# A change to a kernel

A Trainium2 kernel in raw Bass. Each change is traced through the code before it is run; then its result is given, and at the end why.

## The inputs

From the reference program:

~~~python
kernel_name = 'mk_xattn_ffn_d1_seqx_r8_6b2e9e'
~~~

The reference program's inputs, by name, type and shape:

~~~text
x: float32 [32, 128, 128]
ctx_1024: float32 [32, 128, 128]
L0_xattn_Wq: float32 [128, 128]
L0_xattn_bq: float32 [128]
L0_xattn_Wk: float32 [128, 128]
L0_xattn_bk: float32 [128]
L0_xattn_Wv: float32 [128, 128]
L0_xattn_bv: float32 [128]
L0_xattn_Wo: float32 [128, 128]
L0_xattn_bo: float32 [128]
L0_ffn_wqkv: float32 [2, 128, 1536]
L0_ffn_q_scale: float32 [2, 64]
L0_ffn_k_scale: float32 [2, 64]
L0_ffn_wo: float32 [2, 512, 128]
L0_ffn_ln_g: float32 [2, 128]
L0_ffn_ln_b: float32 [2, 128]
L0_ffn_w1: float32 [2, 128, 682]
L0_ffn_b1: float32 [2, 682]
L0_ffn_w2: float32 [2, 341, 128]
L0_ffn_b2: float32 [2, 128]
~~~

## The kernel

This version passes the check below. Parts that the changes do not touch are left out, as marked.

~~~python
from contextlib import ExitStack
import concourse.bass as bass
from concourse import mybir
fp32 = mybir.dt.float32
bf16 = mybir.dt.bfloat16
ALU = mybir.AluOpType
ACT = mybir.ActivationFunctionType
AX = mybir.AxisListType
LEAD = 4
class Signal:
    def __init__(self, sem, per):
        self.sem, self.per = sem, per
def after(signal, g, k=None):
    return (g + LEAD) * signal.per + (signal.per if k is None else k)
def pipeline(eng, step, count, lags):
    head = lags + lags % 2
    for t in range(head):
        step(t, t % 2, lambda lag, t=t: lag <= t)
    with eng.Fori(head // 2, count // 2) as pair:
        step(2 * pair, 0, lambda lag: True)
        step(2 * pair + 1, 1, lambda lag: True)
    for t in range(count, count + lags):
        step(t, t % 2, lambda lag, t=t: t - lag < count)
def build(nc, ins, out):
    x, ctx_in = ins["x"], ins["ctx_1024"]
    NS, T, D = x.shape
    HX, DX = 16, 8
    HL, DL = 8, 64
    LAYERS = ins["L0_ffn_wqkv"].shape[0]
    INNER = HL * DL
    HID = ins["L0_ffn_w2"].shape[1]
    NJ = (HID + 127) // 128
    REST = HID - 128 * (NJ - 1)
    CH = 4
    EPS = 1e-5
    SCALE_X = float(DX) ** -0.5
    SCALE_L = 8.0
    NG, GW, SLOTS = HX // 2, 2 * DX, 6
# ... lines 39 to 45 stand in the diff
            return ctx.enter_context(nc.sbuf_tensor(name, shape, dt))
        def signal(name, per=1):
            return Signal(ctx.enter_context(nc.semaphore(name)), per)
        x_all = sb("x_all", [128, NS, D])
        y_all = sb("y_all", [128, NS, D])
        ident = sb("ident", [128, 128])
        identb = sb("identb", [128, 128], bf16)
        shiftm = sb("shiftm", [128, 128])
        bandm = sb("bandm", [128, CH * 128], bf16)
        ropex = sb("ropex", [128, 2, DX])
        ropel = sb("ropel", [128, 4, DL])
        scales = sb("scales", [128, 4, DL])
        tab = sb("tab", [128, 4, DL])
        gmask = sb("gmask", [128, 2])
        selin = sb("selin", [3 * HX, HX])
        sel = sb("sel", [3 * HX, HX, 128], bf16)
        nhalf = sb("nhalf", [128, 2 * HL])
        wx_in = sb("wx_in", [128, 4, D])
        wx = sb("wx", [128, 4, D])
        biasx = sb("biasx", [128, 3 * D])
        box = sb("box", [128, D])
        wqkv = sb("wqkv", [128, 3 * INNER])
        wol = sb("wol", [128, INNER // 128, D])
        w1 = sb("w1", [128, 2 * HID])
# ... lines 70 to 109 left out
        oT = sb("oT", [128, INNER])
# ... lines 111 to 113 left out
        ps = ctx.enter_context(nc.psum_tensor("ps", [128, 8, 512], fp32))
        S = lambda n: ctx.enter_context(nc.semaphore(n))
# ... lines 116 to 132 left out
        l_yb, l_ht, l_htc = signal("l_yb"), signal("l_ht"), signal("l_htc", 2)
        l_qk, l_vp = signal("l_qk"), signal("l_vp")
        l_raw, l_sq, l_v, l_ss, l_ssc, l_rn = (signal(n) for n in ("l_raw", "l_sq", "l_v", "l_ss", "l_ssc", "l_rn"))
        l_t2, l_t1, l_add, l_rot = signal("l_t2", 2), signal("l_t1"), signal("l_add"), signal("l_rot")
        l_qkt, l_qktc = signal("l_qkt"), signal("l_qktc")
        l_s, l_max, l_sub, l_exp, l_pt, l_ptc, l_pv, l_rsum, l_o = (
            signal(n, HL // CH) for n in ("l_s", "l_max", "l_sub", "l_exp", "l_pt", "l_ptc", "l_pv", "l_rsum", "l_o"))
        l_ot, l_otc, l_wo = signal("l_ot"), signal("l_otc"), signal("l_wo")
        y_attn = signal("y_attn")
        f_yb, f_sh, f_stat, f_mv, f_ve, f_rstd = (signal(n) for n in ("f_yb", "f_sh", "f_stat", "f_mv", "f_ve", "f_rstd"))
        f_norm, f_t, f_tc, f_w1 = signal("f_norm", 2), signal("f_t"), signal("f_tc"), signal("f_w1", 2)
# ... lines 144 to 161 left out
        def _(eng):
# ... lines 163 to 170 left out
            def load(t, p):
                eng.dma_start(x_all[:, bass.ds(t, 1), :], x[bass.ds(t, 1), :, :].rearrange("s t d -> t s d"))\
                   .then_inc(x_in[p], 16)
                eng.dma_start(ctxb[:, p:p + 1, :], ctx_in[bass.ds(t, 1), :, :].rearrange("s t d -> t s d"))\
# ... lines 175 to 177 left out
            with eng.Fori(1, NS // 2) as pair:
# ... lines 179 to 187 left out
            with eng.Fori(0, LAYERS) as layer:
                def of(name):
                    return ins["L0_ffn_" + name][bass.ds(layer, 1)]
                eng.wait_ge(l_qk.sem, after(l_qk, layer * NS - 1))
                settle(eng)
                eng.wait_ge(l_vp.sem, after(l_vp, layer * NS - 1))
                settle(eng)
                eng.wait_ge(l_wo.sem, after(l_wo, layer * NS - 1))
                settle(eng)
                eng.wait_ge(l_t1.sem, after(l_t1, layer * NS - 1))
                settle(eng)
                eng.dma_start(wqkv[:, :], of("wqkv").rearrange("a d n -> d (a n)")).then_inc(wl_in, 16)
                eng.dma_start(wol[:, :, :], of("wo").rearrange("a (c p) n -> p (a c) n", p=128)).then_inc(wl_in, 16)
# ... lines 201 to 206 left out
                eng.wait_ge(f_w1.sem, after(f_w1, layer * NS - 1))
                settle(eng)
                eng.wait_ge(f_w2.sem, after(f_w2, layer * NS - 1))
                settle(eng)
                eng.wait_ge(f_hid.sem, after(f_hid, layer * NS - 1))
                settle(eng)
                eng.wait_ge(f_tc.sem, after(f_tc, layer * NS - 1))
# ... lines 214 to 229 left out
            n = NS // OUT_CHUNKS
# ... lines 231 to 236 left out
        def _(eng):
# ... lines 238 to 241 left out
            for i in range(4):
                mm = eng.transpose(ps[:, 0, i * 128:(i + 1) * 128], wx_in[:, i, :], ident[:, :])
            mm.then_inc(setup_t, 1)
            eng.wait_ge(setup_e, 1)
            eng.wait_ge(setup_v, N_SETUP)
            def step_x(t, p, active):
# ... lines 248 to 260 left out
                def project_out():
                    g = t - X_OUT
                    bank1_read()
                    eng.wait_ge(x_o.sem, after(x_o, g))
                    eng.matmul(ps[:, 1, 384:512], oT[:, 0:128], wx[:, 3, :], start=True, stop=True)\
                       .then_inc(x_wo.sem, 1)
# ... lines 267 to 273 left out
                def project_qk():
                    g, b = t - X_PROJ, (p - X_PROJ) % 2
                    eng.wait_ge(x_trc.sem, after(x_trc, g))
                    eng.matmul(ps[:, 1, 0:128], hT[:, b, 0, :], wx[:, 0, :], start=True, stop=True)
                    eng.matmul(ps[:, 1, 128:256], hT[:, b, 1, :], wx[:, 1, :], start=True, stop=True)\
                       .then_inc(x_proj.sem, 1)
                def parts_T(i):
# ... lines 281 to 283 left out
                    for n in range(4):
                        mm = eng.matmul(ps[0:KG, 2 + i % 2, n * 128:(n + 1) * 128],
                                        parts[:, b, i // 2, (i % 2) * 4 + n, :, :].rearrange("p s d -> p (s d)"),
                                        identb[:, :], start=True, stop=True)
                    mm.then_inc(x_qkt.sem, 1)
                def scores(c):
# ... lines 290 to 292 left out
                    for n in range(2):
                        mm = eng.matmul(ps[:, 4 + c % 2, n * 256:(n + 1) * 256], qx[:, b, 2 * c + n, :],
                                        kx[:, b, 2 * c + n, :, :].rearrange("p a b -> p (a b)"), start=True, stop=True)
                    mm.then_inc(x_s.sem, 1)
# ... lines 297 to 347 left out
                    parts_T(1)
                if active(X_WEIGH):
                    scores_T(4)
                if active(X_PARTS):
                    project_v()
                if active(X_OUT):
                    project_out()
                if active(X_PROJ):
                    project_in()
                if active(X_PARTS):
                    parts_T(2)
                    parts_T(3)
                if active(X_WEIGH):
                    scores_T(5)
                if active(X_SCORE):
                    maxima_T()
                if active(X_PROJ):
                    project_qk()
            pipeline(eng, step_x, NS, X_Y)
            with eng.Fori(0, LAYERS) as layer:
                base = layer * NS
                def step_l(t, p, active):
                    def tokens_T():
# ... lines 371 to 376 stand in the diff
                        eng.wait_ge(l_htc.sem, after(l_htc, g))
                        eng.wait_ge(l_sq.sem, after(l_sq, g - 1))
                        for c in range(2):
                            mm = eng.matmul(ps[:, 1 + c, :], hT[:, b, 0, :], wqkv[:, c * INNER:(c + 1) * INNER],
                                            start=True, stop=True)
                        mm.then_inc(l_qk.sem, 1)
                    def project_v():
# ... lines 384 to 389 stand in the diff
                        g, b = base + t - L_SCORE, (p - L_SCORE) % 2
                        eng.wait_ge(l_rot.sem, after(l_rot, g))
                        eng.wait_ge(l_sub.sem, after(l_sub, g - 1))
                        for i in range(2 * INNER // 128):
                            mm = eng.transpose(ps[:, 4 + i // 4, (i % 4) * 128:(i % 4 + 1) * 128],
                                               rot[:, b, i * 128:(i + 1) * 128], ident[:, :])
                        mm.then_inc(l_qkt.sem, 1)
                    def scores():
                        g, b = base + t - L_SCORE, (p - L_SCORE) % 2
                        eng.wait_ge(l_qktc.sem, after(l_qktc, g))
                        for c in range(2):
                            eng.matmul(ps[:, 4 + c, :], identb[:, :], bandm[:, :], start=True, stop=True)
                        for h in range(HL):
                            r, c, s = DL * (h % 2), h % 2, h // 2
                            q = qkT[r:r + DL, b, s * 128:(s + 1) * 128]
                            k = qkT[r:r + DL, b, INNER + s * 128:INNER + (s + 1) * 128]
                            mm = eng.matmul(ps[:, 4 + c, s * 128:(s + 1) * 128], q, k,
                                            start=False, stop=True, skip_group_check=True)
                            if s == CH - 1:
                                mm.then_inc(l_s.sem, 1)
# ... lines 410 to 419 stand in the diff
                        mm.then_inc(l_pt.sem, 1)
                    def weigh(c):
                        g, b = base + t - L_WEIGH, (p - L_WEIGH) % 2
                        eng.wait_ge(l_ptc.sem, after(l_ptc, g, c + 1))
                        if c == 0:
                            eng.wait_ge(l_v.sem, after(l_v, g))
                        for s in range(CH):
                            mm = eng.matmul(ps[:, 6 + c, s * (DL + 1):(s + 1) * (DL + 1)],
# ... lines 428 to 470 stand in the diff
                        eng.wait_ge(f_yb.sem, after(f_yb, g))
                        eng.wait_ge(f_norm.sem, after(f_norm, g - 2))
                        eng.matmul(ps[:, 5 * b, 0:D // 2], shiftm[:, :], yb[:, b, D // 2:D], start=True, stop=True)\
                           .then_inc(f_sh.sem, 1)
                    def tokens_T():
                        g, b = base + t - F_NORM, (p - F_NORM) % 2
                        eng.wait_ge(f_norm.sem, after(f_norm, g))
                        eng.wait_ge(f_tc.sem, after(f_tc, g - 1))
                        eng.transpose(ps[:, 1, 0:128], xn[:, b, :], ident[:, :]).then_inc(f_t.sem, 1)
                    def expand():
                        g, b = base + t - F_UP, (p - F_UP) % 2
                        eng.wait_ge(f_tc.sem, after(f_tc, g))
                        eng.wait_ge(f_hid.sem, after(f_hid, g - 2))
                        for half, bank in ((1, 3 + 4 * b), (0, 2 + 4 * b)):
                            for j in range(NJ):
                                lo = half * HID + 128 * j
                                mm = eng.matmul(ps[0:rows(j), bank, j * 128:(j + 1) * 128],
                                                w1[:, lo:lo + rows(j)], hT[:, b, 0, :], start=True, stop=True)
                            mm.then_inc(f_w1.sem, 1)
                    def contract():
                        g, b = base + t - F_DOWN, (p - F_DOWN) % 2
                        eng.wait_ge(f_hid.sem, after(f_hid, g))
                        eng.wait_ge(y_in.sem, after(y_in, g + NS - 1))
                        for j in range(NJ):
                            k = rows(j) + (j == NJ - 1)
                            mm = eng.matmul(ps[:, 4, 0:128], hid[0:k, b, j, :], w2[0:k, j, :],
                                            start=(j == 0), stop=(j == NJ - 1))
                        mm.then_inc(f_w2.sem, 1)
                    if active(F_STAT):
                        shift()
                    if active(F_UP):
                        expand()
                    if active(F_DOWN):
                        contract()
# ... lines 505 to 510 stand in the diff
            begin(eng, x_trc, x_hi, x_qkc, x_toptc, x_exp, x_pvc, l_htc, l_raw, l_sq, l_v, l_qktc, l_exp, l_ptc, l_otc,
                  f_tc, f_gate)
            eng.wait_ge(setup_t, 1)
            eng.activation(wx[:, :, :].rearrange("p a b -> p (a b)"), ps[:, 0, :], ACT.Copy).then_inc(setup_e, 1)
            def step_x(t, p, active):
                def tokens_T():
                    g, b = t - X_PROJ, (p - X_PROJ) % 2
                    eng.wait_ge(x_tr.sem, after(x_tr, g))
                    eng.wait_ge(x_proj.sem, after(x_proj, g - 2))
                    eng.wait_ge(x_vproj.sem, after(x_vproj, g - 2))
                    eng.activation(hT[:, b, :, :].rearrange("p a b -> p (a b)"), ps[:, 1, 0:256], ACT.Copy)\
                       .then_inc(x_trc.sem, 1)
                def high_parts(i):
                    g, b = t - X_ROT, (p - X_ROT) % 2
                    eng.wait_ge(x_rot.sem, after(x_rot, g))
                    eng.wait_ge(x_qkt.sem, after(x_qkt, g - 2))
                    eng.activation(parts[:, b, i, :, HIGH[i], :],
                                   bc(rot[:, b, i * D:(i + 1) * D].rearrange("p (g d) -> p g d", d=GW).unsqueeze(2),
                                      [128, NG, 3, GW]), ACT.Copy).then_inc(x_hi.sem, 1)
                def parts_T(i, lag=X_PARTS):
                    g, b = t - lag, (p - lag) % 2
                    eng.wait_ge(x_qkt.sem, after(x_qkt, g, i + 1))
                    eng.wait_ge(x_st.sem, after(x_st, g - 2))
                    src = ps[0:KG, 2 + i % 2, :].rearrange("p (g t) -> p g t", t=128)
                    if i < 2:
                        eng.activation(qx[:, b, 4 * i:4 * i + 4, :], src, ACT.Copy).then_inc(x_qkc.sem, 1)
                    else:
                        n = 4 * (i - 2)
                        eng.activation(kx[:, b, n:n + 4, 0, :], src, ACT.Copy, scale=gmask[0:KG, 0:1])
                        eng.activation(kx[:, b, n:n + 4, 1, :], src, ACT.Copy, scale=gmask[0:KG, 1:2])\
                           .then_inc(x_qkc.sem, 1)
                def maxima_T():
# ... lines 543 to 545 left out
                    eng.activation(topT[:, :], ps[0:3 * HX, 0, 0:128], ACT.Copy).then_inc(x_toptc.sem, 1)
# ... lines 547 to 552 left out
                def outputs():
# ... lines 554 to 556 left out
                    for s in range(2):
                        own, other = slice(64 * s, 64 * (s + 1)), slice(64 * (1 - s), 64 * (2 - s))
                        for i, part in enumerate((own, other)):
                            eng.activation(ox[own, i, :], ps[part, 7, s * 128:(s + 1) * 128], ACT.Copy)\
# ... lines 561 to 576 left out
                if active(X_PROJ):
                    tokens_T()
# ... lines 579 to 584 left out
            pipeline(eng, step_x, NS, X_Y)
            with eng.Fori(0, LAYERS) as layer:
                base = layer * NS
                def step_l(t, p, active):
                    def tokens_T():
                        g, b = base + t - L_PROJ, (p - L_PROJ) % 2
                        eng.wait_ge(l_ht.sem, after(l_ht, g))
                        eng.wait_ge(l_vp.sem, after(l_vp, g - 2))
                        H = D // 2
                        eng.activation(hT[0:H, b, 0, :], ps[0:H, 0, 0:128], ACT.Copy).then_inc(l_htc.sem, 1)
                        eng.activation(hT[H:D, b, 0, 1:128], ps[H:D, 0, 0:127], ACT.Copy).then_inc(l_htc.sem, 1)
                    def prob_T(c):
                        g = base + t - L_WEIGH
                        eng.wait_ge(l_pt.sem, after(l_pt, g, c + 1))
                        eng.wait_ge(l_pv.sem, after(l_pv, g - 1, c + 1))
                        eng.activation(probT[:, c * CH:(c + 1) * CH, :].rearrange("p a b -> p (a b)"),
                                       ps[:, 6 + c, :], ACT.Copy).then_inc(l_ptc.sem, 1)
                    def raw_qk():
                        g, b = base + t - L_PROJ, (p - L_PROJ) % 2
                        eng.wait_ge(l_qk.sem, after(l_qk, g))
                        eng.wait_ge(l_t1.sem, after(l_t1, g - 2))
                        eng.wait_ge(l_t2.sem, after(l_t2, g - 2))
                        eng.activation(raw[:, b, :, :].rearrange("p a b -> p (a b)"),
                                       ps[:, 1:3, :].rearrange("p a b -> p (a b)"), ACT.Copy).then_inc(l_raw.sem, 1)
                    def square_qk():
                        g = base + t - L_PROJ
                        eng.wait_ge(l_ss.sem, after(l_ss, g - 1))
                        eng.activation(sq[:, :], ps[:, 1:3, :].rearrange("p a b -> p (a b)"), ACT.Square)\
                           .then_inc(l_sq.sem, 1)
                    def value():
                        g, b = base + t - L_ROT, (p - L_ROT) % 2
                        eng.wait_ge(l_vp.sem, after(l_vp, g))
                        eng.wait_ge(l_pv.sem, after(l_pv, g - 2))
                        eng.activation(vl[:, b, :, 0:DL], ps[:, 3, :].rearrange("p (h d) -> p h d", d=DL), ACT.Copy)\
                           .then_inc(l_v.sem, 1)
                    def qk_T():
                        g, b = base + t - L_SCORE, (p - L_SCORE) % 2
                        eng.wait_ge(l_qkt.sem, after(l_qkt, g))
                        eng.wait_ge(l_s.sem, after(l_s, g - 2))
                        eng.activation(qkT[:, b, :], ps[:, 4:6, :].rearrange("p a b -> p (a b)"), ACT.Copy)\
                           .then_inc(l_qktc.sem, 1)
                    def exps(c):
                        g, b = base + t - L_SCORE, (p - L_SCORE) % 2
                        eng.wait_ge(l_sub.sem, after(l_sub, g, c + 1))
# ... lines 629 to 658 stand in the diff
                        eng.wait_ge(f_t.sem, after(f_t, g))
                        eng.wait_ge(f_w1.sem, after(f_w1, g - 2))
                        eng.activation(hT[:, b, 0, :], ps[:, 1, 0:128], ACT.Identity, scale=lgb[:, 0:1],
                                       bias=lgb[:, 1:2]).then_inc(f_tc.sem, 1)
                    def gates():
                        g, b = base + t - F_UP, (p - F_UP) % 2
                        eng.wait_ge(f_w1.sem, after(f_w1, g, 1))
                        eng.wait_ge(f_hid.sem, after(f_hid, g - 2))
                        for j in range(NJ):
                            eng.activation(gate[0:rows(j), b, j, :], ps[0:rows(j), 3 + 4 * b, j * 128:(j + 1) * 128],
                                           ACT.Gelu, bias=b1[0:rows(j), 1, j:j + 1]).then_inc(f_gate.sem, 1)
                    if active(F_UP):
                        gates()
                    if active(F_NORM):
                        tokens_T()
                eng.wait_ge(wf_in, (layer + 1) * (16 * N_WF_IN))
                pipeline(eng, step_f, NS, F_DOWN)
        @block.vector
        def _(eng):
            begin(eng, x_stat, x_mv, x_ve, x_norm, x_bias, x_v, x_rot, x_rest, x_mid, x_lo, x_max, x_rsum, x_o, x_res,
                  x_stat2, x_mv2, x_ve2, y_in, l_ss, l_t1, l_add, l_rot, l_max, l_sub, l_rsum, l_o, y_attn,
                  f_stat, f_mv, f_ve, f_norm, f_hid)
            eng.memset(nhalf[:, :], -0.5).then_inc(setup_v, 1)
# ... lines 682 to 690 left out
            eng.tensor_copy(sel[:, :, :], bc(selin[:, :].unsqueeze(2), [3 * HX, HX, 128])).then_inc(setup_v, 1)
            eng.tensor_copy(bandm[:, :].rearrange("p (a b) -> p a b", a=CH),
                            bc(sq[:, 0:128].unsqueeze(1), [128, CH, 128])).then_inc(setup_v, 1)
            eng.wait_ge(setup_v, N_SETUP)
            def step_x(t, p, active):
                def stats(k):
                    g, b = t - X_STAT, (p - X_STAT) % 2
                    if k == 0:
                        eng.wait_ge(x_in[b], 8 * (g - b + 2))
                        settle(eng)
                        eng.bn_stats(st[:, b, 0, :], x_all[:, bass.ds(t, 1), :]).then_inc(x_stat.sem, 1)
# ... lines 702 to 705 left out
                    if k == 2:
                        eng.wait_ge(x_mv.sem, after(x_mv, g))
                        eng.wait_ge(x_rstd.sem, after(x_rstd, g - 2))
                        eng.tensor_scalar(ve[:, b, :], mv[:, b, 1:2], EPS, None, ALU.add).then_inc(x_ve.sem, 1)
                def normalise():
# ... lines 711 to 713 left out
                    eng.tensor_scalar(xn[:, b, :].unsqueeze(1), x_all[:, bass.ds(g, 1), :], mv[:, b, 0:1],
# ... lines 715 to 720 left out
                def bias_qk():
# ... lines 722 to 724 left out
                    eng.tensor_tensor(raw[:, 0, 0, 0:256], ps[:, 1, 0:256], biasx[:, 0:256], ALU.add)\
                       .then_inc(x_bias.sem, 1)
                def bias_v():
# ... lines 728 to 731 left out
                    for s in range(2):
                        lo = 64 * s
                        eng.tensor_tensor(vdiag[:, b, s, :, lo:lo + DX],
                                          ps[:, 1, 256 + lo:320 + lo].rearrange("p (h d) -> p h d", d=DX),
                                          biasx[:, 256 + lo:320 + lo].rearrange("p (h d) -> p h d", d=DX), ALU.add)\
                           .then_inc(x_v.sem, 1)
                def rotate():
# ... lines 739 to 741 left out
                    eng.tensor_tensor(rot[:, b, 0:256], t1[:, b, 0, 0:256], t2[:, b, 0, 0:256], ALU.add)\
# ... lines 743 to 750 left out
                def middle_parts(i):
                    g, b = t - X_ROT, (p - X_ROT) % 2
                    eng.wait_ge(x_rest.sem, after(x_rest, g))
                    eng.tensor_copy(parts[:, b, i, :, MID[i], :],
                                    bc(rest[:, i * D:(i + 1) * D].rearrange("p (g d) -> p g d", d=GW).unsqueeze(2),
# ... lines 756 to 775 left out
                def o_norm():
# ... lines 777 to 779 left out
                    eng.tensor_tensor(oT[:, 0:128], ox[:, 0, :], rsx[:, :], ALU.mult).then_inc(x_o.sem, 1)
                def residual():
                    g = t - X_OUT
                    bank1_written()
                    eng.wait_ge(x_wo.sem, after(x_wo, g))
                    eng.wait_ge(x_bo.sem, after(x_bo, g))
                    xi = x_all[:, bass.ds(g, 1), :]
                    eng.tensor_tensor(xi, ps[:, 1, 384:512].unsqueeze(1), xi, ALU.add).then_inc(x_res.sem, 1)
                def stats2(k):
                    g, b = t - X_Y, (p - X_Y) % 2
                    if k == 0:
                        eng.wait_ge(x_res.sem, after(x_res, g))
                        settle(eng)
                        eng.bn_stats(st2[:, b, :], x_all[:, bass.ds(g, 1), :]).then_inc(x_stat2.sem, 1)
# ... lines 794 to 797 left out
                    if k == 2:
                        eng.wait_ge(x_mv2.sem, after(x_mv2, g))
                        eng.wait_ge(x_rstd2.sem, after(x_rstd2, g - 2))
                        eng.tensor_scalar(ve2[:, b, :], mv2[:, b, 1:2], EPS, None, ALU.add).then_inc(x_ve2.sem, 1)
                def normalise_y():
                    g, b = t - X_Y, (p - X_Y) % 2
                    eng.wait_ge(x_rstd2.sem, after(x_rstd2, g))
                    eng.tensor_scalar(y_all[:, bass.ds(g, 1), :], x_all[:, bass.ds(g, 1), :],
# ... lines 806 to 847 left out
                if active(X_OUT):
                    residual()
            pipeline(eng, step_x, NS, X_Y)
            with eng.Fori(0, LAYERS) as layer:
                base = layer * NS
# ... lines 853 to 858 left out
                def step_l(t, p, active):
                    flat = t1[:, 0, :, :].rearrange("p a b -> p (a b)")
                    def cosines():
                        g, b = base + t - L_ROT, (p - L_ROT) % 2
                        eng.wait_ge(l_raw.sem, after(l_raw, g))
                        eng.wait_ge(l_rot.sem, after(l_rot, g - 1))
                        eng.tensor_tensor(t1[:, 0, :, :].rearrange("p a (h d) -> p a h d", d=DL),
                                          raw[:, b, :, :].rearrange("p a (h d) -> p a h d", d=DL),
                                          bc(tab[:, 0:4:2, :].unsqueeze(2), [128, 2, HL, DL]), ALU.mult)\
                           .then_inc(l_t1.sem, 1)
                    def squares():
                        g, b = base + t - L_ROT, (p - L_ROT) % 2
                        eng.wait_ge(l_sq.sem, after(l_sq, g))
                        eng.wait_ge(l_ssc.sem, after(l_ssc, g - 2))
                        eng.tensor_reduce(ss[:, b, :], sq[:, :].rearrange("p (h d) -> p h d", d=DL), AX.X, ALU.add)\
                           .then_inc(l_ss.sem, 1)
                    def add_sines():
                        g, b = base + t - L_ROT, (p - L_ROT) % 2
                        eng.wait_ge(l_t1.sem, after(l_t1, g))
                        eng.wait_ge(l_t2.sem, after(l_t2, g))
                        eng.tensor_tensor(flat, flat, t2[:, b, :, :].rearrange("p a b -> p (a b)"), ALU.add)\
                           .then_inc(l_add.sem, 1)
                    def unit_norm():
                        g, b = base + t - L_ROT, (p - L_ROT) % 2
                        eng.wait_ge(l_add.sem, after(l_add, g))
                        eng.wait_ge(l_rn.sem, after(l_rn, g))
                        eng.wait_ge(l_qkt.sem, after(l_qkt, g - 2))
                        eng.tensor_tensor(rot[:, b, :].rearrange("p (h d) -> p h d", d=DL),
                                          flat.rearrange("p (h d) -> p h d", d=DL),
                                          bc(rn[:, b, :].unsqueeze(2), [128, 2 * HL, DL]), ALU.mult)\
                           .then_inc(l_rot.sem, 1)
                    def maxima(c):
                        g, b = base + t - L_SCORE, (p - L_SCORE) % 2
                        eng.wait_ge(l_s.sem, after(l_s, g, c + 1))
                        eng.tensor_reduce(top[:, b, c * CH:(c + 1) * CH],
                                          ps[:, 4 + c, :].rearrange("p (h k) -> p h k", k=128), AX.X, ALU.max)\
                           .then_inc(l_max.sem, 1)
                    def subtract(c):
                        g, b = base + t - L_SCORE, (p - L_SCORE) % 2
                        eng.wait_ge(l_max.sem, after(l_max, g, c + 1))
                        eng.wait_ge(l_pt.sem, after(l_pt, g - 2, c + 1))
                        eng.tensor_tensor(prob[:, b, c * CH:(c + 1) * CH, :],
                                          ps[:, 4 + c, :].rearrange("p (h k) -> p h k", k=128),
                                          bc(top[:, b, c * CH:(c + 1) * CH].unsqueeze(2), [128, CH, 128]),
                                          ALU.subtract).then_inc(l_sub.sem, 1)
                    def inv_sums(c):
                        g = base + t - L_WEIGH
                        o = ps[:, 6 + c, 0:CH * (DL + 1)].rearrange("p (h d) -> p h d", d=DL + 1)
                        eng.wait_ge(l_pv.sem, after(l_pv, g, c + 1))
                        eng.reciprocal(rsum[:, c * CH:(c + 1) * CH].unsqueeze(2), o[:, :, DL:DL + 1])\
                           .then_inc(l_rsum.sem, 1)
                    def o_norm(c):
                        g = base + t - L_WEIGH
                        o = ps[:, 6 + c, 0:CH * (DL + 1)].rearrange("p (h d) -> p h d", d=DL + 1)
                        eng.wait_ge(l_rsum.sem, after(l_rsum, g, c + 1))
                        eng.wait_ge(l_ot.sem, after(l_ot, g - 1))
                        eng.tensor_tensor(o_sb[:, :].rearrange("p (s c d) -> p c s d", c=2, d=DL)[:, c, :, :],
                                          o[:, :, 0:DL],
# ... lines 917 to 931 stand in the diff
                        subtract(0)
                        subtract(1)
                    if active(L_WEIGH):
                        inv_sums(0)
# ... lines 936 to 946 stand in the diff
                        g, b = base + t - F_STAT, (p - F_STAT) % 2
                        if k == 0:
                            eng.wait_ge(f_sh.sem, after(f_sh, g))
                            settle(eng)
                            eng.bn_stats(st[:, b, 0, :], yb[:, b, 0:H])
                            eng.bn_stats(st[:, b, 1, :], ps[:, 5 * b, 0:H]).then_inc(f_stat.sem, 1)
                        if k == 1:
                            eng.wait_ge(f_stat.sem, after(f_stat, g))
                            settle(eng)
                            eng.bn_aggr(mv[:, b, :], st[:, b, :, :].rearrange("p a b -> p (a b)"))\
                               .then_inc(f_mv.sem, 1)
                        if k == 2:
                            eng.wait_ge(f_mv.sem, after(f_mv, g))
                            eng.wait_ge(f_rstd.sem, after(f_rstd, g - 2))
                            eng.tensor_scalar(ve[:, b, :], mv[:, b, 1:2], EPS, None, ALU.add).then_inc(f_ve.sem, 1)
                    def normalise():
                        g, b = base + t - F_NORM, (p - F_NORM) % 2
                        eng.wait_ge(f_rstd.sem, after(f_rstd, g))
                        eng.wait_ge(f_t.sem, after(f_t, g - 2))
                        eng.tensor_scalar(xn[:, b, 0:H], yb[:, b, 0:H], mv[:, b, 0:1], rstd[:, b, :],
                                          ALU.subtract, ALU.mult).then_inc(f_norm.sem, 1)
                        eng.tensor_scalar(xn[:, b, H:D], ps[:, 5 * b, 0:H], mv[:, b, 0:1], rstd[:, b, :],
                                          ALU.subtract, ALU.mult).then_inc(f_norm.sem, 1)
                    def gated(j):
# ... lines 971 to 976 left out
                        eng.scalar_tensor_tensor(hid[0:n, b, j, :], ps[0:n, 2 + 4 * b, j * 128:(j + 1) * 128],
                                                 b1[0:n, 0, j:j + 1], gate[0:n, b, j, :], ALU.add, ALU.mult)\
                           .then_inc(f_hid.sem, 1)
                    def residual():
                        g = base + t - F_DOWN
                        yi = y_all[:, bass.ds(t - F_DOWN, 1), :]
                        eng.wait_ge(f_w2.sem, after(f_w2, g))
                        eng.wait_ge(f_yb.sem, after(f_yb, g))
                        eng.tensor_tensor(yi, ps[:, 4, 0:128].unsqueeze(1), yi, ALU.add).then_inc(y_in.sem, 1)
# ... lines 986 to 995 left out
                    if active(F_DOWN):
                        residual()
                assert NJ == 3
                eng.wait_ge(wf_in, (layer + 1) * (16 * N_WF_IN))
                pipeline(eng, step_f, NS, F_DOWN)
            n = NS // 4
            eng.wait_ge(y_in.sem, after(y_in, (LAYERS + 1) * NS - 1))
            for c in range(4):
                part = x_all[:, c * n:(c + 1) * n, :]
                eng.tensor_tensor(part, part, y_all[:, c * n:(c + 1) * n, :], ALU.add).then_inc(out_add, 1)
        @block.gpsimd
        def _(eng):
# ... lines 1008 to 1010 left out
            def step_x(t, p, active):
# ... lines 1012 to 1042 left out
                def add_bo():
                    g = t - X_ROT
                    xi = x_all[:, bass.ds(g, 1), :]
                    eng.wait_ge(x_norm.sem, after(x_norm, g))
                    eng.tensor_tensor(xi, xi, box[:, :].unsqueeze(1), ALU.add).then_inc(x_bo.sem, 1)
# ... lines 1048 to 1062 left out
            pipeline(eng, step_x, NS, X_Y)
            with eng.Fori(0, LAYERS) as layer:
                base = layer * NS
                def step_l(t, p, active):
                    def copy_y():
                        g, b = base + t - L_PROJ, (p - L_PROJ) % 2
                        eng.wait_ge(y_in.sem, after(y_in, g))
                        eng.wait_ge(l_ht.sem, after(l_ht, g - 2))
                        settle(eng)
                        eng.tensor_copy(yb[:, b:b + 1, :], y_all[:, bass.ds(t - L_PROJ, 1), :]).then_inc(l_yb.sem, 1)
                    def rotary():
                        g, b = base + t - L_ROT, (p - L_ROT) % 2
                        H2 = DL // 2
                        eng.wait_ge(l_raw.sem, after(l_raw, g))
                        eng.wait_ge(l_add.sem, after(l_add, g - 2))
                        r = raw[:, b, :, :].rearrange("p a (h d) -> p a h d", d=DL)
                        w = t2[:, b, :, :].rearrange("p a (h d) -> p a h d", d=DL)
                        for dst, src in ((slice(0, H2), slice(H2, DL)), (slice(H2, DL), slice(0, H2))):
                            eng.tensor_tensor(w[:, :, :, dst], r[:, :, :, src],
                                              bc(tab[:, 1:4:2, dst].unsqueeze(2), [128, 2, HL, H2]), ALU.mult)\
                               .then_inc(l_t2.sem, 1)
                    def inv_norm():
                        g, b = base + t - L_ROT, (p - L_ROT) % 2
                        eng.wait_ge(l_ss.sem, after(l_ss, g))
                        settle(eng)
                        eng.tensor_scalar(ssc[:, :], ss[:, b, :], 1e-24, 1.0, ALU.max, ALU.mult).then_inc(l_ssc.sem, 1)
                        eng.wait_ge(l_ssc.sem, after(l_ssc, g))
                        eng.wait_ge(l_rot.sem, after(l_rot, g - 2))
                        eng.tensor_tensor(rn[:, b, :], ssc[:, :], nhalf[:, :], ALU.pow).then_inc(l_rn.sem, 1)
                    if active(L_PROJ):
                        copy_y()
                    if active(L_ROT):
# ... lines 1095 to 1101 stand in the diff
                        eng.wait_ge(y_attn.sem, after(y_attn, g))
                        eng.wait_ge(f_norm.sem, after(f_norm, g - 2))
                        eng.wait_ge(f_sh.sem, after(f_sh, g - 2))
                        settle(eng)
                        eng.tensor_copy(yb[:, b:b + 1, :], y_all[:, bass.ds(t - F_STAT, 1), :]).then_inc(f_yb.sem, 1)
                    def inv_std():
                        g, b = base + t - F_STAT, (p - F_STAT) % 2
                        eng.wait_ge(f_ve.sem, after(f_ve, g))
                        eng.wait_ge(f_norm.sem, after(f_norm, g - 2))
                        eng.tensor_tensor(rstd[:, b, :], ve[:, b, :], nhalf[:, 0:1], ALU.pow).then_inc(f_rstd.sem, 1)
                    if active(F_STAT):
                        copy_y()
                        inv_std()
                pipeline(eng, step_f, NS, F_DOWN)
_INS = ["x", "ctx_1024", "L0_xattn_Wq", "L0_xattn_bq", "L0_xattn_Wk", "L0_xattn_bk", "L0_xattn_Wv", "L0_xattn_bv",
        "L0_xattn_Wo", "L0_xattn_bo", "L0_ffn_wqkv", "L0_ffn_q_scale", "L0_ffn_k_scale", "L0_ffn_wo", "L0_ffn_ln_g",
        "L0_ffn_ln_b", "L0_ffn_w1", "L0_ffn_b1", "L0_ffn_w2", "L0_ffn_b2"]
def constants(T, DX, HX, DL):
    import numpy as np
    f = np.float32
    ident = np.eye(128, dtype=f)
    shift = np.eye(128, k=1, dtype=f)
    i, j = np.arange(T)[:, None], np.arange(T)[None, :]
    band = np.where((i < j) | (i > j + 64), f(-1e30), f(0))
# ... lines 1126 to 1135 left out
    base = (half + f(0.4 * DL)) / f(1.4 * DL)
# ... lines 1137 to 1159 left out
~~~

## The check

Each version is built for the chip and then run in the instruction-level simulator with its race detector on. The run must end, and the outputs must be finite and agree with the reference within bounds. A version can fail by a data race, a semaphore race, a deadlock, NaN or inf, wrong values, a read of memory that it has not written, or a refusal by the build. The simulator fills memory that was never written with NaN and refuses most reads of bytes that still belong to an earlier tile. The race detector takes semaphore waits and drains, with what follows from them, as order. Queue order serves between TensorE's matmuls and transposes, except in the row-tile case below; on another engine it does not order a compute instruction's write after an earlier compute instruction's read, whatever the distance. It also counts as data races, when nothing orders them, two engines on one PSUM bank and 32-partition quadrant, reads included; two matmuls from different row tiles of one tiling mode into one bank and quadrant; and two Pool instructions in which different Q7 cores both read or both write the same 16 partitions, the cores being counted from each operand's start partition. A wait on an engine's compute instruction covers its earlier compute instructions. Most reads of SBUF or PSUM bytes last written under another tensor's name are refused, padding included.

## Change 1, to the kernel above

~~~diff
--- before.py
+++ after.py
@@ -39,7 +39,7 @@
     KG = SLOTS * GW
     HIGH, MID, LOW = (slice(0, 3), slice(2, 5)), (slice(3, 6, 2), slice(0, 6, 5)), (4, 1)
     X_STAT, X_PROJ, X_ROT, X_PARTS, X_SCORE, X_WEIGH, X_OUT, X_Y = range(8)
-    L_PROJ, L_ROT, L_SCORE, L_WEIGH = range(4)
+    L_PROJ, L_ROT, L_SCORE, L_WEIGH, L_OUT = range(5)
     F_STAT, F_NORM, F_UP, F_DOWN = range(4)
     with ExitStack() as ctx:
         def sb(name, shape, dt=fp32):
@@ -371,6 +371,8 @@
                         g, b = base + t - L_PROJ, (p - L_PROJ) % 2
                         eng.wait_ge(l_yb.sem, after(l_yb, g))
                         eng.wait_ge(l_htc.sem, after(l_htc, g - 1))
+                        if active(L_OUT + 1):
+                            eng.wait_ge(y_attn.sem, after(y_attn, g - L_OUT - 1))
                         eng.transpose(ps[:, 0, 0:128], yb[:, b, :], ident[:, :]).then_inc(l_ht.sem, 1)
                     def project_qk():
                         g, b = base + t - L_PROJ, (p - L_PROJ) % 2
@@ -384,6 +386,7 @@
                         g, b = base + t - L_ROT, (p - L_ROT) % 2
                         eng.wait_ge(l_htc.sem, after(l_htc, g))
                         eng.wait_ge(l_v.sem, after(l_v, g - 1))
+                        eng.wait_ge(l_otc.sem, after(l_otc, g - 3))
                         eng.matmul(ps[:, 3, :], hT[:, b, 0, :], wqkv[:, 2 * INNER:3 * INNER],
                                    start=True, stop=True).then_inc(l_vp.sem, 1)
                     def qk_T():
@@ -410,10 +413,7 @@
                     def prob_T(c):
                         g, b = base + t - L_WEIGH, (p - L_WEIGH) % 2
                         eng.wait_ge(l_exp.sem, after(l_exp, g, c + 1))
-                        if c == 0:
-                            eng.wait_ge(l_otc.sem, after(l_otc, g - 1))
-                        else:
-                            eng.wait_ge(y_attn.sem, after(y_attn, g - 1))
+                        eng.wait_ge(l_o.sem, after(l_o, g - 1, c + 1))
                         for h in range(c * CH, (c + 1) * CH):
                             mm = eng.transpose(ps[:, 6 + c, (h % CH) * 128:(h % CH + 1) * 128],
                                                prob[:, b, h, :], ident[:, :])
@@ -428,43 +428,48 @@
                                             probT[:, c * CH + s, :], vl[:, b, 2 * s + c, :], start=True, stop=True)
                         mm.then_inc(l_pv.sem, 1)
                     def o_T():
-                        g = base + t - L_WEIGH
+                        g = base + t - L_OUT
                         eng.wait_ge(l_o.sem, after(l_o, g))
+                        if active(L_SCORE):
+                            eng.wait_ge(l_v.sem, after(l_v, g + 2))
                         for i in range(INNER // 128):
-                            mm = eng.transpose(ps[:, 6, i * 128:(i + 1) * 128],
+                            mm = eng.transpose(ps[:, 3, i * 128:(i + 1) * 128],
                                                o_sb[:, i * 128:(i + 1) * 128], ident[:, :])
                         mm.then_inc(l_ot.sem, 1)
                     def project_out():
-                        g = base + t - L_WEIGH
+                        g = base + t - L_OUT
                         eng.wait_ge(l_otc.sem, after(l_otc, g))
+                        eng.wait_ge(y_attn.sem, after(y_attn, g - 1))
+                        if active(L_PROJ):
+                            eng.wait_ge(l_htc.sem, after(l_htc, g + L_OUT))
                         NB = INNER // 128
                         for i in range(NB):
-                            mm = eng.matmul(ps[:, 7, 0:128], oT[:, i * 128:(i + 1) * 128], wol[:, i, :],
+                            mm = eng.matmul(ps[:, 0, 128:256], oT[:, i * 128:(i + 1) * 128], wol[:, i, :],
                                             start=(i == 0), stop=(i == NB - 1))
                         mm.then_inc(l_wo.sem, 1)
+                    if active(L_PROJ):
+                        tokens_T()
                     if active(L_SCORE):
                         qk_T()
                     if active(L_WEIGH):
                         prob_T(0)
                         prob_T(1)
+                    if active(L_OUT):
+                        o_T()
                     if active(L_PROJ):
-                        tokens_T()
+                        project_qk()
                     if active(L_SCORE):
                         scores()
                     if active(L_WEIGH):
                         weigh(0)
                         weigh(1)
-                    if active(L_PROJ):
-                        project_qk()
-                    if active(L_WEIGH):
-                        o_T()
+                    if active(L_OUT):
+                        project_out()
                     if active(L_ROT):
                         project_v()
-                    if active(L_WEIGH):
-                        project_out()
                 eng.wait_ge(wl_in, (layer + 1) * (16 * N_WL))
                 eng.wait_ge(setup_v, N_SETUP)
-                pipeline(eng, step_l, NS, L_WEIGH)
+                pipeline(eng, step_l, NS, L_OUT)
                 def step_f(t, p, active):
                     def shift():
                         g, b = base + t - F_STAT, (p - F_STAT) % 2
@@ -505,6 +510,7 @@
                     if active(F_NORM):
                         tokens_T()
                 eng.wait_ge(wf_in, (layer + 1) * (16 * N_WF_IN))
+                eng.wait_ge(y_attn.sem, after(y_attn, base + NS - 1))
                 pipeline(eng, step_f, NS, F_DOWN)
         @block.scalar
         def _(eng):
@@ -629,30 +635,29 @@
                         s = prob[:, b, c * CH:(c + 1) * CH, :].rearrange("p a b -> p (a b)")
                         eng.activation(s, s, ACT.Exp, scale=SCALE_L).then_inc(l_exp.sem, 1)
                     def o_T():
-                        g = base + t - L_WEIGH
+                        g = base + t - L_OUT
                         eng.wait_ge(l_ot.sem, after(l_ot, g))
                         eng.wait_ge(l_wo.sem, after(l_wo, g - 1))
-                        eng.activation(oT[:, :], ps[:, 6, :], ACT.Copy).then_inc(l_otc.sem, 1)
+                        eng.activation(oT[:, :], ps[:, 3, :], ACT.Copy).then_inc(l_otc.sem, 1)
+                    if active(L_PROJ):
+                        tokens_T()
                     if active(L_SCORE):
                         qk_T()
                     if active(L_WEIGH):
                         prob_T(0)
                         prob_T(1)
+                    if active(L_OUT):
+                        o_T()
                     if active(L_PROJ):
-                        tokens_T()
+                        raw_qk()
+                        square_qk()
                     if active(L_SCORE):
                         exps(0)
                         exps(1)
-                    if active(L_PROJ):
-                        raw_qk()
-                    if active(L_WEIGH):
-                        o_T()
-                    if active(L_PROJ):
-                        square_qk()
                     if active(L_ROT):
                         value()
                 eng.wait_ge(shift_zero, layer + 1)
-                pipeline(eng, step_l, NS, L_WEIGH)
+                pipeline(eng, step_l, NS, L_OUT)
                 def step_f(t, p, active):
                     def tokens_T():
                         g, b = base + t - F_NORM, (p - F_NORM) % 2
@@ -917,15 +922,16 @@
                                           bc(rsum[:, c * CH:(c + 1) * CH].unsqueeze(2), [128, CH, DL]),
                                           ALU.mult).then_inc(l_o.sem, 1)
                     def residual():
-                        g = base + t - L_WEIGH
-                        yi = y_all[:, bass.ds(t - L_WEIGH, 1), :]
+                        g = base + t - L_OUT
+                        yi = y_all[:, bass.ds(t - L_OUT, 1), :]
                         eng.wait_ge(l_wo.sem, after(l_wo, g))
                         eng.wait_ge(l_yb.sem, after(l_yb, g))
-                        eng.tensor_tensor(yi, ps[:, 7, 0:128].unsqueeze(1), yi, ALU.add).then_inc(y_attn.sem, 1)
+                        eng.tensor_tensor(yi, ps[:, 0, 128:256].unsqueeze(1), yi, ALU.add).then_inc(y_attn.sem, 1)
                     if active(L_ROT):
                         squares()
                         cosines()
                         add_sines()
+                        unit_norm()
                     if active(L_SCORE):
                         maxima(0)
                         maxima(1)
@@ -936,11 +942,9 @@
                         inv_sums(1)
                         o_norm(0)
                         o_norm(1)
-                    if active(L_ROT):
-                        unit_norm()
-                    if active(L_WEIGH):
+                    if active(L_OUT):
                         residual()
-                pipeline(eng, step_l, NS, L_WEIGH)
+                pipeline(eng, step_l, NS, L_OUT)
                 def step_f(t, p, active):
                     H = D // 2
                     def stats(k):
@@ -1095,7 +1099,7 @@
                         rotary()
                         inv_norm()
                 eng.wait_ge(tab_ready, (layer + 1) * 4)
-                pipeline(eng, step_l, NS, L_WEIGH)
+                pipeline(eng, step_l, NS, L_OUT)
                 def step_f(t, p, active):
                     def copy_y():
                         g, b = base + t - F_STAT, (p - F_STAT) % 2
~~~

### Trace

1. Hunks in order.
- `L_OUT` = 4 is added as a fifth stage.
- PE `tokens_T` gains a `y_attn` wait under `active(L_OUT + 1)` (bank 0).
- PE `project_v` gains an `l_otc(g - 3)` wait (bank 3).
- PE `prob_T` waits `l_o(g - 1, c + 1)` instead of `l_otc`/`y_attn` (banks 6, 7).
- PE `o_T` moves to lag 4 and from bank 6 to bank 3, with an `l_v(g + 2)` wait. `project_out` moves to lag 4 and from bank 7 to bank 0 columns 128:256, with `y_attn(g - 1)` and `l_htc(g + L_OUT)`. The PE call order changes and the lag count becomes 4.
- PE `step_f` is preceded by a wait for the layer's last `y_attn`.
- ACT: `o_T` reads bank 3 at lag 4, and the calls are reordered.
- Vector: `residual` has lag 4 and reads bank 0, `unit_norm` moves earlier. Pool: only the lag count changes.

2. Pipeline bounds. With lags 4, `head = lags + lags % 2` = 4, so t = 0..3 are peeled, `Fori(2, NS // 2)` starts at t = 4, and the tail is t = NS..NS+3. Stage L_OUT handles item t-4: first item 0 at t = 4, last item NS-1 at t = NS+3. All four compute queues pass `L_OUT`. Slice `bass.ds(t - L_OUT, 1)` runs 0..NS-1. Parities of the older stages are unchanged, since head was 4 before as well (3 + 1).

3. Bank 0, Vector read against the next PE write. PE step t begins with `tokens_T` for item t. The last `project_out` was in step t-1, for item t-5. The wait is `after(y_attn, g - L_OUT - 1)`, item t-5. At t = 4 in layer 0 it is item -1: value (-1+4)+1 = 4, which the four lead increments meet. At t = 5 it is item 0, value 5. For t = 0..3, `active(5)` is `5 <= t`, false, and no `project_out` has yet run in this layer; in later layers the old ones were closed by the new wait before `step_f`. At t = 4 in layer 1 the value is NS+4, exactly the previous layer's total.

4. Bank 0, ACT read against `project_out`. Can PE write columns 128:256 while ACT copies columns 0:128? `project_out` at step t waits `l_htc(g + L_OUT)`, item t; `l_htc` has per = 2, so both activation halves are covered. In the tail L_PROJ is inactive, but step NS-1 already waited for item NS-1. The tail's successive `project_out`s are held apart by `y_attn(g - 1)`.

5. Bank 0, ACT read against Vector read, a collision too. `residual` for t-4 follows `l_wo(t-4)`, which follows the wait on `l_htc(t)`. The next ACT read follows `l_ht(t+1)`, whose PE transpose waited `y_attn(t-4)`. The two reads are ordered both ways. No accumulation is broken either: the four `project_out` matmuls are contiguous on PE with `start=(i == 0)`, so no other flag clears bank 0's bits between them.

6. Bank 3. ACT is the only reader in `step_l`. `project_v` of step t-1 filled item t-2; its reader is `value`, and `o_T` at step t waits `l_v(g + 2)` = (t-4)+2 = t-2. Where L_SCORE is inactive, t ≥ NS+2; step NS+1 already waited for item NS-1. The other direction: `project_v` at step t, item t-1, waits `l_otc(g - 3)` = t-4, precisely the item whose `o_T` ran in this step. At t = 1, layer 0, it is item -3, value 2, met by the lead. At t = NS it is NS-4, issued in that same step.

7. Banks 6 and 7. Vector's readers of item g-1 there are now `inv_sums(c)` and `o_norm(c)` only. `prob_T(c)` waits `after(l_o, g - 1, c + 1)`; o_norm(0) precedes o_norm(1), so half c is done and the preceding `inv_sums` too. The first wait is 3*2+1 = 7, under 8 lead increments. ACT's copy is closed by `l_ptc` before `weigh`. The removed `l_otc` and `y_attn` waits guarded reads that have left these banks.

8. SBUF reuse. `o_sb`: `o_norm` of item t-3 waits `l_ot(t-4)`, and `o_T` in PE step t waits the full `l_o(t-4)`. `oT`: ACT's copy waits `l_wo(g - 1)`, and PE waits `l_otc(g)`. `rsum` has a write after a read on the same engine: `inv_sums(c)` of g waits `l_pv(g)`, PE's `weigh` comes after `prob_T`, which waited `l_o(g - 1, c + 1)`, so the order survives. `ssc` on Pool: `l_ss(g)` comes after Vector's `unit_norm(g-1)`, which waited `l_rn(g-1)`; moving `unit_norm` earlier keeps that. `t1`: `cosines` still waits `l_rot(g - 1)`.

9. `yb` at the boundary. Pool's `step_f` `copy_y` now waits `y_attn(base)`, which alone does not cover the last transposes. Pool's `rotary` of item NS-1 waited `l_raw(NS-1)`, behind `l_qk`, behind PE's final `tokens_T`. Covered. `wol` reload waits the last `l_wo`, its only reader's signal.

10. Deadlock, middle step t. PE: tokens_T(t) needs Vector's `residual(t-5)` from Vector step t-1, which needs `l_wo(t-5)`, PE step t-1. qk_T(t-2) needs `l_rot(t-2)` and `l_sub(t-3)`, Vector step t-1. prob_T(t-3) needs `l_exp`, ACT t-1, and `l_o(t-4)`, Vector t-1. o_T needs earlier-step signals. project_qk needs `l_htc(t)`, ACT's first call, and `l_sq(t-1)`. scores needs `l_qktc(t-2)`, ACT's second call. weigh needs `l_ptc`, third. project_out needs `l_otc(t-4)`, fourth on ACT, ahead of `raw_qk`.

ACT's `square_qk` needs `l_ss(t-1)`: Vector's first call in step t, fed by ACT step t-1. `exps` needs `l_sub(t-2)`: Vector has `unit_norm(t-1)` first, needing Pool's `l_rn(t-1)`, from `l_raw(t-1)` and `l_ss(t-1)`, both available. `maxima` needs `l_s(t-2)`, for which PE needs in step t nothing beyond ACT's early calls and Pool's `copy_y`. `value` needs `l_pv(t-3)` and `l_vp(t-1)`; `project_v` waits only `l_htc`, `l_v(t-2)`, `l_otc(t-4)`. No cycle appears.

11. Phase changes. PE's wait `after(y_attn, base + NS - 1)` precedes `shift` into banks 0 and 5. Vector reaches that count after `l_wo(NS-1)`, already issued. It also covers Vector's earlier bank 5 reads and, through `l_wo`, ACT's last bank 3 read before `expand` writes bank 3. Returning to the next layer, `contract` waited `f_hid(NS-1)`, which follows Vector's last `normalise` read of bank 0/5 and, through the gate operand, ACT's bank 3 reads. The guard lines of `gated` are left out but unchanged. Going from the x phase, first touches of banks 0 and 3 are at t = 0 and t = 1 as before.

12. Operands. A transpose output of 4 x 128 fp32 fills one 2 KiB bank; `ps[:, 0, 128:256]` stays in one bank; Vector takes one PSUM input in `residual`. No buffer is new. Each waited semaphore has one incrementing engine.

13. Weighing. Nothing found stands open. The riskiest new access is `project_out` in bank 0, shared by PE, ACT and Vector; it is closed by `l_htc(g + L_OUT)` together with the `y_attn(g - L_OUT - 1)` wait in `tokens_T`, and in the tail by `y_attn(g - 1)`. The forecast is that this version passes.

Verdict before the run: it passes the check (chance of passing: 93 in 100).

### Result

The version passed the check.

## Why change 1 passed

A near version failed with a data race:

~~~text
PsumBankConflict: PSUM bank conflict (core 0): DVE READ(ps) and the earlier PE WRITE(ps) both use PSUM bank 0, partitions 0-31, and nothing orders them: the earlier instruction is PE instruction #4005 and engine DVE is only synchronized with PE instructions through #4004.
Prior Instruction I-2133 :  PE Matmult wait:S[f_norm]>=R[PE_tmp_2130] out=[dt.float32@ps_set:[[4096, 128], [1, 64]]] in=[dt.float32@yb_set+64:[[256, 128], [1, 64]], dt.float32@shiftm_set:[[128, 128], [1, 128]]] start_tensor_calc=True stop_tensor_calc=True tile_size=(128, 128) tile_position=(0, 0)  update:S[f_sh]++1
[cut]
~~~

From that version to this one (the hunks that bear on the fault; 5 others are left out):

~~~diff
--- before.py
+++ after.py
@@ -510,4 +511,5 @@
                         tokens_T()
                 eng.wait_ge(wf_in, (layer + 1) * (16 * N_WF_IN))
+                eng.wait_ge(y_attn.sem, after(y_attn, base + NS - 1))
                 pipeline(eng, step_f, NS, F_DOWN)
         @block.scalar
~~~

The easiest place to break is the hand-over from attention to feed-forward. `project_out` now accumulates into `ps[:, 0, 128:256]`, and Vector's `residual` reads it. `shift` writes `ps[:, 5 * b, 0:D // 2]`, which is bank 0 when b is 0.

`shift` itself waits only on `f_yb(g)` and `f_norm(g - 2)`. Pool's `copy_y` produces `f_yb(base)` after `y_attn(base)`, the first item's residual, so neither wait covers the last residual. The added `eng.wait_ge(y_attn.sem, after(y_attn, base + NS - 1))` ahead of `step_f` does.

The near version lacks that line. Its message names a PE matmul waiting on `f_norm`, reading `yb_set+64`, writing 64 columns and updating `f_sh`: this is `shift` with b = 0. The Vector read is not printed. It is likely `residual` of the last item, because Vector is synchronised through #4004, likely the last `project_out`, and `shift` is #4005. Different columns do not help: the rule, in the message and in the Trainium skill's PSUM page, goes by bank and 32-partition quadrant.

Inside the loop, `y_attn(g - L_OUT - 1)` in `tokens_T`, `y_attn(g - 1)` and `l_htc(g + L_OUT)` in `project_out` keep bank 0's three users apart.

The trace in hindsight. The forecast was right. Step 11 decided it: it puts the `y_attn` wait for item NS-1 ahead of `shift` into banks 0 and 5, the ordering that the near version lacks. Steps 3 to 5 close bank 0 within the loop. Recounted values hold: 4 and 5 in step 3, NS+4 for layer 1, 7 against 8 in step 7, 2 in step 6.



Step 13 ranks `project_out` inside the loop as riskiest, while the near run broke at the phase boundary. Step 11's return to the next layer leans on `gated`, whose waits are left out. The pass settles that hand-over and step 10's freedom from deadlock for the simulator; nothing was run on a chip.

To carry over. When a software-pipelined stage moves its matmul output to another PSUM bank, check that bank's first writer in the following phase as well as its users in the loop: where that writer is another engine on the same 32-partition quadrant, the last item's read must be ordered before it, even if the columns differ.
